# Reordering of the attention half of the window unit on the TensorEngine and ScalarEngine queues

A Trainium2 kernel in raw Bass, reviewed for correctness before it was run.

## The reference

~~~python
import numpy as np
import jax
import jax.numpy as jnp
def _softmax(x, axis=-1):
    return jax.nn.softmax(x, axis=axis)
def _gelu(x):
    return jax.nn.gelu(x, approximate=True)
def _silu(x):
    return jax.nn.silu(x)
def _sigmoid(x):
    return jax.nn.sigmoid(x)
def _layernorm(x, axis=-1, eps=1e-05):
    m = jnp.mean(x, axis=axis, keepdims=True)
    v = jnp.var(x, axis=axis, keepdims=True)
    return (x - m) / jnp.sqrt(v + eps)
def _scatter_add(tgt, idx, src, axis=0):
    return tgt.at[idx].add(src)
def _segment_sum(src, seg, n):
    return jax.ops.segment_sum(src, seg, n)
kernel_name = 'mk_adaln_d1_jaxref_r8_1e1e9a'
def setup_inputs(seed: int=0):
    np.random.seed(seed)
    _w = jnp.asarray
    def _L0_attn_setup():
        import jax, jax.numpy as jnp
        import numpy as np
        NUM_HEADS = 16
        def _heads(t, B, N, H, hd):
            return t.reshape(B, N, H, hd).transpose(0, 2, 1, 3)
        key = jax.random.key(seed)
        ks = jax.random.split(key, 9)
        B, N, D = (2, 256, 128)
        w = 0.02
        return {'x': jax.random.normal(ks[0], (B, N, D), dtype=jnp.float32), 'wq': jax.random.normal(ks[1], (D, D), dtype=jnp.float32) * w, 'bq': jax.random.normal(ks[2], (D,), dtype=jnp.float32) * w, 'wk': jax.random.normal(ks[3], (D, D), dtype=jnp.float32) * w, 'bk': jax.random.normal(ks[4], (D,), dtype=jnp.float32) * w, 'wv': jax.random.normal(ks[5], (D, D), dtype=jnp.float32) * w, 'bv': jax.random.normal(ks[6], (D,), dtype=jnp.float32) * w, 'wo': jax.random.normal(ks[7], (D, D), dtype=jnp.float32) * w, 'bo': jax.random.normal(ks[8], (D,), dtype=jnp.float32) * w}
    _L0_attn_in = _L0_attn_setup()
    def _L0_ffn_setup():
        import jax, jax.numpy as jnp
        import numpy as np
        DIM = 128
        DEPTH = 6
        HEADS = 16
        DIM_HEAD = 64
        WINDOW = 32
        INNER = HEADS * DIM_HEAD
        DIM_INNER = int(DIM * 4 * 2 / 3)
        QK_SCALE = 8.0
        def shift_tokens(t):
            a, s = jnp.split(t, 2, -1)
            s = jnp.pad(s, ((0, 0), (1, 0), (0, 0)))[:, :-1]
            return jnp.concatenate([a, s], -1)
        def l2norm(t):
            return t / jnp.maximum(jnp.linalg.norm(t, axis=-1, keepdims=True), 1e-12)
        def rotate_half(x):
            x1, x2 = jnp.split(x, 2, -1)
            return jnp.concatenate([-x2, x1], -1)
        def rotary_tables(n):
            half = jnp.arange(0, DIM_HEAD, 2, dtype=jnp.float32)
            inv_freq = 1.0 / 10000.0 ** (half / DIM_HEAD)
            t = jnp.arange(n, dtype=jnp.float32)
            freqs = t[:, None] * inv_freq[None, :]
            freqs = jnp.concatenate([freqs, freqs], -1)
            base_scale = (half + 0.4 * DIM_HEAD) / (1.4 * DIM_HEAD)
            power = (t - n // 2) / (WINDOW // 2)
            scale = base_scale[None, :] ** power[:, None]
            scale = jnp.concatenate([scale, scale], -1)
            return (freqs, scale)
        def local_attention(q, k, v):
            b, h, n, d = q.shape
            w = WINDOW
            nw = n // w
            bq = q.reshape(b, h, nw, w, d)
            bk = k.reshape(b, h, nw, w, d)
            bv = v.reshape(b, h, nw, w, d)
            def look(t):
                p = jnp.pad(t, ((0, 0), (0, 0), (1, 0), (0, 0), (0, 0)))
                return jnp.concatenate([p[:, :, :nw], p[:, :, 1:]], axis=3)
            bk2, bv2 = (look(bk), look(bv))
            seq = jnp.arange(n).reshape(nw, w)
            seq_p = jnp.pad(seq, ((1, 0), (0, 0)), constant_values=-1)
            jt = jnp.concatenate([seq_p[:nw], seq_p[1:]], axis=1)
            it = seq[:, :, None]
            jb = jt[:, None, :]
            mask = (it < jb) | (it > jb + w) | (jb == -1)
            sim = jnp.einsum('bhwie,bhwje->bhwij', bq, bk2) * QK_SCALE
            sim = jnp.where(mask, -jnp.finfo(sim.dtype).max, sim)
            attn = jax.nn.softmax(sim, -1)
            out = jnp.einsum('bhwij,bhwje->bhwie', attn, bv2)
            return out.reshape(b, h, n, d)
        def attn_layer(x, Wqkv, qs, ksc, Wo):
            b, n, _ = x.shape
            qkv = x @ Wqkv
            q, k, v = jnp.split(qkv, 3, -1)
            sh = lambda t: t.reshape(b, n, HEADS, DIM_HEAD).transpose(0, 2, 1, 3)
            q, k, v = (sh(q), sh(k), sh(v))
            q = l2norm(q) * qs
            k = l2norm(k) * ksc
            freqs, scale = rotary_tables(n)
            cos, sin = (jnp.cos(freqs), jnp.sin(freqs))
            q = q * cos * scale + rotate_half(q) * sin * scale
            inv = 1.0 / scale
            k = k * cos * inv + rotate_half(k) * sin * inv
            out = local_attention(q, k, v)
            out = out.transpose(0, 2, 1, 3).reshape(b, n, INNER)
            return out @ Wo
        def ffn_layer(x, g, bln, W1, b1, W2, b2):
            mu = x.mean(-1, keepdims=True)
            var = ((x - mu) ** 2).mean(-1, keepdims=True)
            xn = (x - mu) / jnp.sqrt(var + 1e-05) * g + bln
            hg = xn @ W1 + b1
            a, gate = jnp.split(hg, 2, -1)
            return a * jax.nn.gelu(gate, approximate=False) @ W2 + b2
        key = jax.random.key(seed)
        ks = jax.random.split(key, 8)
        B, N = (2, 256)
        init = lambda k, shape: jax.random.normal(k, shape, jnp.float32) * 0.02
        return {'x': jax.random.normal(ks[0], (B, N, DIM), jnp.float32), 'Wqkv': init(ks[1], (DEPTH, DIM, 3 * INNER)), 'q_scale': jnp.ones((DEPTH, DIM_HEAD), jnp.float32), 'k_scale': jnp.ones((DEPTH, DIM_HEAD), jnp.float32), 'Wo': init(ks[2], (DEPTH, INNER, DIM)), 'ln_g': jnp.ones((DEPTH, DIM), jnp.float32), 'ln_b': jnp.zeros((DEPTH, DIM), jnp.float32), 'W1': init(ks[3], (DEPTH, DIM, 2 * DIM_INNER)), 'b1': jnp.zeros((DEPTH, 2 * DIM_INNER), jnp.float32), 'W2': init(ks[4], (DEPTH, DIM_INNER, DIM)), 'b2': jnp.zeros((DEPTH, DIM), jnp.float32)}
    _L0_ffn_in = _L0_ffn_setup()
    _L0_c = _w((lambda *s: np.random.randn(*s).astype(np.float32) * 0.05)(8, 128))
    _L0_wmod = _w((lambda *s: np.random.randn(*s).astype(np.float32) * 0.05)(128, 6 * 128) * 128 ** (-0.5))
    _d = {'L0_attn_x': _L0_attn_in['x'], 'L0_attn_wq': _L0_attn_in['wq'], 'L0_attn_bq': _L0_attn_in['bq'], 'L0_attn_wk': _L0_attn_in['wk'], 'L0_attn_bk': _L0_attn_in['bk'], 'L0_attn_wv': _L0_attn_in['wv'], 'L0_attn_bv': _L0_attn_in['bv'], 'L0_attn_wo': _L0_attn_in['wo'], 'L0_attn_bo': _L0_attn_in['bo'], 'L0_ffn_Wqkv': _L0_ffn_in['Wqkv'], 'L0_ffn_q_scale': _L0_ffn_in['q_scale'], 'L0_ffn_k_scale': _L0_ffn_in['k_scale'], 'L0_ffn_Wo': _L0_ffn_in['Wo'], 'L0_ffn_ln_g': _L0_ffn_in['ln_g'], 'L0_ffn_ln_b': _L0_ffn_in['ln_b'], 'L0_ffn_W1': _L0_ffn_in['W1'], 'L0_ffn_b1': _L0_ffn_in['b1'], 'L0_ffn_W2': _L0_ffn_in['W2'], 'L0_ffn_b2': _L0_ffn_in['b2'], 'L0_c': _L0_c, 'L0_wmod': _L0_wmod}
    _x0 = _d['L0_attn_x']
    _d['L0_attn_x'] = jax.random.normal(jax.random.fold_in(jax.random.key(seed), 1), (8, 256, 128), dtype=_x0.dtype)
    del _x0
    return _d
def reference(L0_attn_x, L0_attn_wq, L0_attn_bq, L0_attn_wk, L0_attn_bk, L0_attn_wv, L0_attn_bv, L0_attn_wo, L0_attn_bo, L0_ffn_Wqkv, L0_ffn_q_scale, L0_ffn_k_scale, L0_ffn_Wo, L0_ffn_ln_g, L0_ffn_ln_b, L0_ffn_W1, L0_ffn_b1, L0_ffn_W2, L0_ffn_b2, L0_c, L0_wmod):
    def _L0_attn_ref(x, wq, bq, wk, bk, wv, bv, wo, bo):
        import jax, jax.numpy as jnp
        import numpy as np
        NUM_HEADS = 16
        def _heads(t, B, N, H, hd):
            return t.reshape(B, N, H, hd).transpose(0, 2, 1, 3)
        B, N, D = x.shape
        H = NUM_HEADS
        hd = D // H
        q = _heads(x @ wq.T + bq, B, N, H, hd)
        k = _heads(x @ wk.T + bk, B, N, H, hd)
        v = _heads(x @ wv.T + bv, B, N, H, hd)
        q2 = jnp.sum(q * q, axis=-1)
        k2 = jnp.sum(k * k, axis=-1)
        qk = jnp.einsum('bhid,bhjd->bhij', q, k)
        d2 = jnp.maximum(q2[..., :, None] + k2[..., None, :] - 2.0 * qk, 1e-12)
        attn = jax.nn.softmax(-jnp.sqrt(d2), axis=-1)
        out = jnp.einsum('bhij,bhjd->bhid', attn, v)
        out = out.transpose(0, 2, 1, 3).reshape(B, N, D)
        return out @ wo.T + bo
    def _L0_ffn_ref(x, Wqkv, q_scale, k_scale, Wo, ln_g, ln_b, W1, b1, W2, b2):
        import jax, jax.numpy as jnp
        import numpy as np
        DIM = 128
        DEPTH = 6
        HEADS = 16
        DIM_HEAD = 64
        WINDOW = 32
        INNER = HEADS * DIM_HEAD
        DIM_INNER = int(DIM * 4 * 2 / 3)
        QK_SCALE = 8.0
        def shift_tokens(t):
            a, s = jnp.split(t, 2, -1)
            s = jnp.pad(s, ((0, 0), (1, 0), (0, 0)))[:, :-1]
            return jnp.concatenate([a, s], -1)
        def l2norm(t):
            return t / jnp.maximum(jnp.linalg.norm(t, axis=-1, keepdims=True), 1e-12)
        def rotate_half(x):
            x1, x2 = jnp.split(x, 2, -1)
            return jnp.concatenate([-x2, x1], -1)
        def rotary_tables(n):
            half = jnp.arange(0, DIM_HEAD, 2, dtype=jnp.float32)
            inv_freq = 1.0 / 10000.0 ** (half / DIM_HEAD)
            t = jnp.arange(n, dtype=jnp.float32)
            freqs = t[:, None] * inv_freq[None, :]
            freqs = jnp.concatenate([freqs, freqs], -1)
            base_scale = (half + 0.4 * DIM_HEAD) / (1.4 * DIM_HEAD)
            power = (t - n // 2) / (WINDOW // 2)
            scale = base_scale[None, :] ** power[:, None]
            scale = jnp.concatenate([scale, scale], -1)
            return (freqs, scale)
        def local_attention(q, k, v):
            b, h, n, d = q.shape
            w = WINDOW
            nw = n // w
            bq = q.reshape(b, h, nw, w, d)
            bk = k.reshape(b, h, nw, w, d)
            bv = v.reshape(b, h, nw, w, d)
            def look(t):
                p = jnp.pad(t, ((0, 0), (0, 0), (1, 0), (0, 0), (0, 0)))
                return jnp.concatenate([p[:, :, :nw], p[:, :, 1:]], axis=3)
            bk2, bv2 = (look(bk), look(bv))
            seq = jnp.arange(n).reshape(nw, w)
            seq_p = jnp.pad(seq, ((1, 0), (0, 0)), constant_values=-1)
            jt = jnp.concatenate([seq_p[:nw], seq_p[1:]], axis=1)
            it = seq[:, :, None]
            jb = jt[:, None, :]
            mask = (it < jb) | (it > jb + w) | (jb == -1)
            sim = jnp.einsum('bhwie,bhwje->bhwij', bq, bk2) * QK_SCALE
            sim = jnp.where(mask, -jnp.finfo(sim.dtype).max, sim)
            attn = jax.nn.softmax(sim, -1)
            out = jnp.einsum('bhwij,bhwje->bhwie', attn, bv2)
            return out.reshape(b, h, n, d)
        def attn_layer(x, Wqkv, qs, ksc, Wo):
            b, n, _ = x.shape
            qkv = x @ Wqkv
            q, k, v = jnp.split(qkv, 3, -1)
            sh = lambda t: t.reshape(b, n, HEADS, DIM_HEAD).transpose(0, 2, 1, 3)
            q, k, v = (sh(q), sh(k), sh(v))
            q = l2norm(q) * qs
            k = l2norm(k) * ksc
            freqs, scale = rotary_tables(n)
            cos, sin = (jnp.cos(freqs), jnp.sin(freqs))
            q = q * cos * scale + rotate_half(q) * sin * scale
            inv = 1.0 / scale
            k = k * cos * inv + rotate_half(k) * sin * inv
            out = local_attention(q, k, v)
            out = out.transpose(0, 2, 1, 3).reshape(b, n, INNER)
            return out @ Wo
        def ffn_layer(x, g, bln, W1, b1, W2, b2):
            mu = x.mean(-1, keepdims=True)
            var = ((x - mu) ** 2).mean(-1, keepdims=True)
            xn = (x - mu) / jnp.sqrt(var + 1e-05) * g + bln
            hg = xn @ W1 + b1
            a, gate = jnp.split(hg, 2, -1)
            return a * jax.nn.gelu(gate, approximate=False) @ W2 + b2
        for i in range(DEPTH):
            x = attn_layer(shift_tokens(x), Wqkv[i], q_scale[i], k_scale[i], Wo[i]) + x
            x = ffn_layer(shift_tokens(x), ln_g[i], ln_b[i], W1[i], b1[i], W2[i], b2[i]) + x
        return x
    x = L0_attn_x
    mod = (_silu(L0_c) @ L0_wmod).reshape(L0_c.shape[0], 6, 1, -1)
    sa, ca, ga, sb, cb, gb = (mod[:, 0], mod[:, 1], mod[:, 2], mod[:, 3], mod[:, 4], mod[:, 5])
    ga = (2 * (ga >= 0) - 1) * jnp.maximum(jnp.abs(ga), 0.25)
    gb = (2 * (gb >= 0) - 1) * jnp.maximum(jnp.abs(gb), 0.25)
    h = _layernorm(x, axis=-1) * (1 + ca) + sa
    x = x + ga * _L0_attn_ref(h, L0_attn_wq, L0_attn_bq, L0_attn_wk, L0_attn_bk, L0_attn_wv, L0_attn_bv, L0_attn_wo, L0_attn_bo)
    h = _layernorm(x, axis=-1) * (1 + cb) + sb
    x = x + gb * _L0_ffn_ref(h, L0_ffn_Wqkv, L0_ffn_q_scale, L0_ffn_k_scale, L0_ffn_Wo, L0_ffn_ln_g, L0_ffn_ln_b, L0_ffn_W1, L0_ffn_b1, L0_ffn_W2, L0_ffn_b2)
    return x
_drawn_inputs = setup_inputs
def setup_inputs(seed=0):
    import zlib
    import numpy as np
    out = dict(_drawn_inputs(seed))
    spreads = {'L0_ffn_q_scale': (1.0, 0.6),
     'L0_ffn_k_scale': (1.0, 0.6),
     'L0_ffn_ln_g': (1.0, 0.6),
     'L0_ffn_ln_b': (0.0, 0.8),
     'L0_ffn_b1': (0.0, 0.8),
     'L0_ffn_b2': (0.0, 0.65)}
    factors = {'L0_attn_wq': 8.0,
     'L0_attn_bq': 8.0,
     'L0_attn_wk': 8.0,
     'L0_attn_bk': 8.0,
     'L0_attn_wv': 8.0,
     'L0_attn_bv': 8.0,
     'L0_attn_wo': 8.0,
     'L0_attn_bo': 8.0,
     'L0_ffn_W1': 7.415,
     'L0_ffn_W2': 7.279}
    for name, (base, spread) in spreads.items():
        noise = np.random.default_rng([zlib.crc32(name.encode()), seed]).standard_normal(out[name].shape)
        drawn = base * np.exp(spread * noise) if base else spread * noise
        out[name] = jnp.asarray(drawn.astype(out[name].dtype))
    for name, factor in factors.items():
        out[name] = (out[name] * factor).astype(out[name].dtype)
    return out
~~~

## The kernel before

This version passed the check below.

Parts that the change does not touch are left out, as marked.

~~~python
import concourse.bass as bass
from concourse import mybir
from contextlib import ExitStack
BATCH, TOKENS, DIM = 8, 256, 128
COLS = BATCH * TOKENS
TILES = TOKENS // 128
HEADS = 16
LAYERS = 6
DH = 64
PAIRS = HEADS // 2
WINDOW = 32
WINDOWS = TOKENS // WINDOW
INNER = HEADS * DH
FF = int(DIM * 4 * 2 / 3)
FFC = 3
FFP = [128, 128, FF - 256]
WA = 4 * INNER + 4
WF = 2 * FF + FFC * DIM + 2 * FFC + 3
QK_SCALE = 8.0
LN_EPS = 1e-5
def adaln_kernel(nc, xT, cT, wmod, w_att1, v_att1, w_att, w_ffn, c_f32, c_bf16, out):
    f32 = mybir.dt.float32
    bf16 = mybir.dt.bfloat16
    ALU = mybir.AluOpType
    ACT = mybir.ActivationFunctionType
    X = mybir.AxisListType.X
    ds = bass.ds
    ctx = ExitStack()
    with ctx:
        def sb(name, shape, dt=f32):
            return ctx.enter_context(nc.sbuf_tensor(name, shape, dt))
        def sem(name):
            return ctx.enter_context(nc.semaphore(name))
# ... lines 34 to 120 left out
        PAD = WINDOW + TOKENS
# ... lines 122 to 148 left out
        PS = [ctx.enter_context(nc.psum_tensor(f"ps{i}", [128, 512], f32)) for i in range(8)]
        pb, sbk, tb, ob = PS[0:2], PS[2:4], PS[4:6], PS[6:8]
        wb = PS[0:2] + PS[6:8]
        S = {}
# ... lines 153 to 160 left out
        sems("pads", "tab", "xs_in", "qk_mm", "raw_done", "cos_done", "swp_in0", "swp_in1", "sin_done", "sq_done",
             "add_done", "nrm_mm", "nrm_sd", "nrm_max", "rinv_done", "rq_mm", "rq_done", "kb_mm", "k_done",
             "v_mm", "v_raw", "v_in0", "v_in1",
             "s_mm", "sc_done", "mx_done", "sub_done", "exp_done", "rs_sum", "rs_done", "tr_mm", "tr_out",
             "pv_mm", "o_done", "y_mm", "x_done")
        sems("f_mean", "f_cent", "f_sq", "f_var", "f_sd", "f_rstd", "f_spread", "f_normed", "f_affine")
# ... lines 167 to 231 left out
        def _(sp):
# ... lines 233 to 245 left out
            def move_unit(H, slot, first, first_two):
                U = 2 * H + slot
# ... lines 248 to 283 left out
        def _(pe):
# ... lines 285 to 399 left out
                some(b_t, B, 1, 0, 1 - sa)
                some(a_scores, A, 3, 0)
                some(b_t, B, 1, 1, 1 - sa)
                some(a_v, A, 1, sa)
                some(a_scores, A, 3, 1)
                some(b_pv, B, 0, 1 - sa)
            dist_step(0, None, None, 0)
            dist_step(1, 0, None, 1)
            with pe.Fori(0, 3) as i2:
                dist_step(2 * i2 + 2, 2 * i2 + 1, 2 * i2, 0)
                dist_step(2 * i2 + 3, 2 * i2 + 2, 2 * i2 + 1, 1)
            dist_step(None, 7, 6, 0)
            dist_step(None, None, 7, 1)
            def ready1(pe):
                pe.wait_ge(S["b_x"], 2 * BATCH)
            ln_pe(pe, 1, xo, ready1, ln_c, ln_q, ln_rs)
            banks = [Bank() for _ in wb]
            def qk(U, j):
                w = (wq, wk)[j // 4]
                n = cur["banks"][j % 4]
                banks[n].take(pe, "raw_done", 8 * U + j + 1)
                for c in range(2):
                    i = pe.matmul(wb[n][:, TOKENS * c:TOKENS * c + TOKENS], w[:, 2 * (j % 4) + c, :],
                                  xs[cur["sa"]][:, WINDOW:PAD], start=True, stop=True)
                i.then_inc(S["qk_mm"], 1)
            def values(U, n):
                b = cur["banks"][n]
                banks[b].take(pe, "v_raw", 4 * U + n + 1)
                a = WINDOW + 128 * (n // 2)
                pe.matmul(wb[b][:, :], xs[cur["sa"]][:, a:a + 128], wv[:, n % 2, :], start=True, stop=True)\
                    .then_inc(S["v_mm"], 1)
            def norms(U, c):
                if c == 0:
                    pe.wait_ge(S["sq_done"], 4 * U + 4)
                    banks[0].take(pe, "nrm_sd", U + 1)
                for g in range(4):
                    i = pe.matmul(pb[0][32 * g:32 * g + 32, 0:TOKENS], slide[:, 30 - 2 * c:62 - 2 * c],
                                  raw[:, 4 * g + c, :], start=(c == 0), stop=(c == 3), skip_group_check=True)
                if c == 3:
                    i.then_inc(S["nrm_mm"], 1)
            def q_norms(U):
                pe.wait_ge(S["rinv_done"], U + 1)
                for t in range(TILES):
                    i = pe.transpose(tb[0][:, 128 * t:128 * t + 128], rinv[:, 128 * t:128 * t + 128], ident)
                i.then_inc(S["rq_mm"], 1)
            def k_norms(U, j):
                banks[j].take(pe, "k_done", 4 * U + j + 1)
                for c in range(2):
                    i = pe.matmul(wb[j][:, TOKENS * c:TOKENS * c + TOKENS], k_sel[:, 2 * j + c, :], rinv,
                                  start=True, stop=True)
                i.then_inc(S["kb_mm"], 1)
            def scores(U, t, slot, quarter):
                if quarter == 0:
                    if t == 0:
                        pe.wait_ge(S["add_done"], 4 * U + 4)
                        pe.wait_ge(S["k_done"], 4 * U + 4)
                        pe.wait_ge(S["rq_done"], U + 1)
                        pe.wait_ge(S[f"v_in{slot}"], 256 * cur["HB"] + 256)
                    if not isinstance(U, int) or 4 * U + 2 * t > 0:
                        pe.wait_ge(S["sc_done"], 4 * U + 2 * t)
                    for v in range(2):
                        pe.matmul(sbk[v][:, :], ident_b, rep(mask_b[t], 1, PAIRS), start=True, stop=False,
                                  skip_group_check=True)
                for c in (2 * quarter, 2 * quarter + 1):
                    for w in range(4):
                        W = 4 * t + w
                        for v in range(2):
                            p = slice(64 * v, 64 * v + 64)
                            i = pe.matmul(sbk[v][32 * w:32 * w + 32, 64 * c:64 * c + 64],
                                          qr[slot][p, c, 32 * W:32 * W + 32], kr[slot][p, c, 32 * W:32 * W + 64],
                                          start=False, stop=(c == PAIRS - 1), skip_group_check=True)
                if quarter == 3:
                    i.then_inc(S["s_mm"], 1)
            def transposes(U, t, step, src):
                for r in range(2):
                    if step:
                        pe.wait_ge(S["tr_out"], 8 * U + 2 * step + r - 1)
                    for c in range(4):
                        i = pe.transpose(tb[r][:, 128 * c:128 * c + 128], src[:, 4 * r + c, :], ident)
                    i.then_inc(S["tr_mm"], 1)
            def p_t(U, t):
                pe.wait_ge(S["exp_done"], 2 * U + t + 1)
                if t == 0:
                    pe.wait_ge(S["rq_done"], U + 1)
                transposes(U, t, (0, 1)[t], pr[t].rearrange("p (c v) j -> p c (v j)", v=2))
            def o_t(U, t):
                pe.wait_ge(S["o_done"], 4 * U + 2 * t + 2)
                transposes(U, t, (2, 3)[t], ow[t])
            def pv(U, t, slot, quarter):
                for c in (2 * quarter, 2 * quarter + 1):
                    for w in range(4):
                        for v in range(2):
                            p = slice(64 * v, 64 * v + 64)
                            i = pe.matmul(sbk[v][32 * w:32 * w + 32, 64 * c:64 * c + 64],
                                          pt[t][p, c, 32 * w:32 * w + 32],
                                          vw[slot][p, 4 * t + w, 64 * c:64 * c + 64], start=True, stop=True,
                                          skip_group_check=True)
                if quarter == 3:
                    i.then_inc(S["pv_mm"], 1)
            def out_proj(U):
                pe.wait_ge(S["tr_out"], 8 * U + 8)
                banks[3].take(pe, "x_done", U + 1)
                for c in range(PAIRS):
                    i = pe.matmul(wb[3][:, 0:TOKENS], wo[:, c, :], ot[:, c, :], start=(c == 0), stop=(c == PAIRS - 1))
                i.then_inc(S["y_mm"], 1)
            cur = {"banks": (0, 1, 2, 3)}
            def win_unit(HA, sa, HB, sb_):
                A, B = HA is not None, HB is not None
                UA, UB = 2 * HA + sa if A else None, 2 * HB + sb_ if B else None
                cur["sa"], cur["HB"] = sa, HB
                ua = UA if A else UB + 1
                for n in range(4):
                    banks[n].enter(("k_done", 4 * ua - 3 + n) if B else None)
                if A:
                    pe.wait_ge(S["xs_in"], 2 * UA + 2)
                def some(part, U, *steps):
                    if U is not None:
                        for n in steps:
                            part(U, n)
                def sc(t, *quarters):
                    if B:
                        for n in quarters:
                            scores(UB, t, sb_, n)
                def out(t, *quarters):
                    if B:
                        for n in quarters:
                            pv(UB, t, sb_, n)
                some(values, UA, 0)
                sc(0, 0, 1)
                some(qk, UA, 0)
                sc(0, 2, 3)
                some(qk, UA, 1)
                sc(1, 0, 1)
                some(qk, UA, 2)
                sc(1, 2, 3)
                some(qk, UA, 3, 4, 5, 6)
                some(p_t, UB, 0)
                some(qk, UA, 7)
                some(p_t, UB, 1)
                some(values, UA, 1)
                out(0, 0, 1)
                some(values, UA, 2)
                out(0, 2, 3)
                some(values, UA, 3)
                some(o_t, UB, 0)
                out(1, 0, 1)
                some(norms, UA, 0, 1)
                out(1, 2, 3)
                some(norms, UA, 2, 3)
                if B:
                    o_t(UB, 1)
                    out_proj(UB)
                if A:
                    if B:
                        pe.wait_ge(S["tr_out"], 8 * UB + 8)
                    q_norms(UA)
                    for j in range(4):
                        k_norms(UA, j)
            def layer(l, more):
                with pe.Fori(0, 3) as h:
                    H = 4 * l + h
                    win_unit(H, 1, H, 0)
                    win_unit(H + 1, 0, H, 1)
                win_unit(4 * l + 3, 1, 4 * l + 3, 0)
                def f_mean(n):
                    pe.wait_ge(S["fs_in"], 12 * l + 3 * n + 3)
                    if n >= 2:
                        pe.wait_ge(S["f_normed"], 4 * l + n - 1)
                    else:
                        pe.wait_ge(S["k_done"], 32 * l + 32)
                    pe.matmul(PS[n % 2][:, :], mean_w, blk(f_s, n), start=True, stop=True).then_inc(S["f_mean"], 1)
                def f_var(n):
                    pe.wait_ge(S["f_sq"], 4 * l + n + 1)
                    if n:
                        pe.wait_ge(S["f_sd"], 4 * l + n)
                    for t in range(4):
                        i = pe.matmul(PS[6][:, 4 * n + t:4 * n + t + 1], f_q[:, 512 * n + 128 * t:512 * n + 128 * t + 128],
                                      mean_w[:, 0:1], start=True, stop=True)
                    i.then_inc(S["f_var"], 1)
                def f_spread(n):
                    pe.wait_ge(S["f_rstd"], 4 * l + n + 1)
                    for t in range(4):
                        i = pe.matmul(PS[n % 2][:, 128 * t:128 * t + 128],
                                      f_rs[:, 4 * n + t:4 * n + t + 1].broadcast_to([128, 128]), ident,
                                      start=True, stop=True)
                    i.then_inc(S["f_spread"], 1)
                U = 8 * l + 7
                cur["HB"] = 4 * l + 3
                banks[3].enter(("k_done", 4 * U + 4))
                f_mean(0)
                f_mean(1)
                for n in range(4):
                    scores(U, 0, 1, n)
                f_var(0)
                for n in range(4):
                    scores(U, 1, 1, n)
                f_var(1)
                f_spread(0)
                f_spread(1)
                p_t(U, 0)
                p_t(U, 1)
                f_mean(2)
                for n in range(4):
                    pv(U, 0, 1, n)
                f_var(2)
                o_t(U, 0)
                for n in range(4):
                    pv(U, 1, 1, n)
                f_spread(2)
                o_t(U, 1)
                out_proj(U)
                pe.wait_ge(S["wf_in"], 16 * l + 16)
                def hidden(n):
                    pe.wait_ge(S["f_affine"], 4 * l + n + 1)
                    for j in range(FFC):
                        m = FFP[j]
                        k = 3 * n + j
                        if k >= 2:
                            pe.wait_ge(S["hh_done"], 12 * l + k - 1)
                        for g in range(2):
                            c = FF * g + 128 * j
                            pe.matmul(PS[2 + 2 * (k % 2) + g][0:m, :], w1[:, c:c + m], blk(f_q, n),
                                      start=True, stop=True).then_inc(S["h_mm"], 1)
                def down(n):
                    if n >= 2:
                        pe.wait_ge(S["xf_done"], 4 * l + n - 1)
                    if n == 0:
                        pe.wait_ge(S["f_normed"], 4 * l + 3)
                    for j in range(FFC):
                        m = FFP[j]
                        pe.wait_ge(S["hh_done"], 12 * l + 3 * n + j + 1)
                        i = pe.matmul(PS[7 * (n % 2)][:, :], w2[0:m, j, :], hh[n % 2][j][0:m, :],
                                      start=(j == 0), stop=(j == FFC - 1))
                    i.then_inc(S["y2_mm"], 1)
                def project(*js):
                    if more:
                        for j in js:
                            qk(8 * l + 8, j)
                hidden(0)
                f_mean(3)
                hidden(1)
                f_var(3)
                down(0)
                f_spread(3)
                hidden(2)
                if more:
                    cur["sa"], cur["banks"] = 0, (1, 2, 1, 2)
                    banks[0].enter(("xf_done", 4 * l + 3))
                    banks[1].enter(("f_normed", 4 * l + 4))
                    banks[2].enter(("f_sd", 4 * l + 4))
                    banks[3].enter(("xf_done", 4 * l + 4))
                    pe.wait_ge(S["wa_in"], 16 * l + 32)
                    pe.wait_ge(S["xs_in"], 16 * l + 18)
                project(0, 1)
                down(1)
                project(2, 3)
                hidden(3)
                project(4, 5)
                down(2)
                project(6, 7)
                down(3)
                if more:
                    for n in range(4):
                        values(8 * l + 8, n)
                    for n in range(4):
                        norms(8 * l + 8, n)
                    q_norms(8 * l + 8)
                    for j in range(4):
                        k_norms(8 * l + 8, j)
                    cur["banks"] = (0, 1, 2, 3)
            pe.wait_ge(S["wa_in"], 16)
            win_unit(0, 0, None, None)
            with pe.Fori(0, LAYERS - 1) as l:
                layer(l, True)
            layer(LAYERS - 1, False)
        @block.vector
        def _(dve):
            chain = [0]
            def step(ins):
                chain[0] += 1
# ... lines 680 to 881 left out
            def win_unit(HA, sa, HB, sb_, b):
                A, B = HA is not None, HB is not None
                UA, UB = 2 * HA + sa if A else None, 2 * HB + sb_ if B else None
                pro = not B
                if B:
                    scale_max(UB, 0, sb_)
                    scale_max(UB, 1, sb_)
                if A:
                    cos_part(UA, 0, sa, pro)
                    cos_part(UA, 1, sa, pro)
                if B:
                    row_sums(UB, 0)
                if A:
                    sin_part(HA, sa, 0)
                if B:
                    row_sums(UB, 1)
                if A:
                    sin_part(HA, sa, 1)
                    cos_part(UA, 2, sa, pro)
                if B:
                    o_norm(UB, 0)
                if A:
                    cos_part(UA, 3, sa, pro)
                    sin_part(HA, sa, 2)
                if B:
                    o_norm(UB, 1)
                if A:
                    sin_part(HA, sa, 3)
                    norm_inv(UA)
                if B:
                    residual(UB, b)
                if A:
                    q_inv(UA, sa)
                    if not pro:
                        dve.wait_ge(S["s_mm"], 2 * UA - 2)
                    for j in range(4):
                        k_scale(UA, j, sa)
            def layer(l, more):
                with dve.Fori(0, 3) as h:
                    H = 4 * l + h
# ... lines 922 to 935 left out
                U = 8 * l + 7
# ... lines 937 to 1008 left out
        def _(act):
# ... lines 1010 to 1025 left out
            def a_sqrt(U, slot, first, last):
                for cc in range(first, last):
                    act.wait_ge(S["a_cl"], 32 * U + 8 * cc + 8)
                    d = dist[slot][:, 4 * cc:4 * cc + 4, :, :]
                    nc.scalar.activation(d, d, ACT.Sqrt).then_inc(S["a_sqrt"], 1)
                if last == 4:
                    nc.scalar.activation(dmin_r[slot], dmin[slot], ACT.Sqrt).then_inc(S["a_sqrt"], 1)
            def b_exp(U, h, slot):
                if h == 0:
                    act.wait_ge(S["a_sqrt"], 5 * U + 5)
                    if not isinstance(U, int) or U > 0:
                        act.wait_ge(S["b_ri"], 4 * U)
                for t in range(TILES):
                    k = 2 * h + t
                    d = dist[slot][:, h, t, :]
                    nc.scalar.activation(d, d, ACT.Exp, scale=-1.0, bias=dmin_r[slot][:, k:k + 1],
                                         accum_out=rsum1[:, k:k + 1]).then_inc(S["b_exp"], 1)
            def b_pa(U, h):
                    act.wait_ge(S["b_t"], 16 * U + h + 1)
                    if h % 4 == 1 and (not isinstance(U, int) or 4 * U + h // 4 >= 2):
                        act.wait_ge(S["b_pv"], 4 * U + h // 4 - 1)
                    nc.scalar.activation(pt1[:, h % 8, :, :], tb[1][:, :].rearrange("p (a t) -> p a t", a=2), ACT.Copy)\
                        .then_inc(S["b_pa"], 1)
            def b_o(U, cc):
                act.wait_ge(S["b_pv"], 4 * U + cc + 1)
                if not isinstance(U, int) or 4 * U + cc >= 2:
                    act.wait_ge(S["b_on"], 4 * U + cc - 1)
                nc.scalar.activation(osb1[cc % 2], ob[0][:, 0:TOKENS], ACT.Copy).then_inc(S["b_o"], 1)
            def dist_step(A, B, C, sa):
                def some(part, U, *args):
                    if U is not None:
                        part(U, *args)
                def exp(*heads):
                    for h in heads:
                        some(b_exp, B, h, 1 - sa)
                def pa(U, *heads):
                    for h in heads:
                        some(b_pa, U, h)
                if sa == 0:
                    some(a_h, A, 0)
                some(a_sq, A, 0)
                pa(C, 9)
                some(a_sqrt, B, 1 - sa, 0, 1)
                some(a_sq, A, 1)
                pa(C, 11)
                some(a_sq, A, 2)
                some(b_o, C, 1)
                some(a_sqrt, B, 1 - sa, 1, 2)
                pa(C, 13)
                some(a_sq, A, 3)
                some(a_sqrt, B, 1 - sa, 2, 3)
                pa(C, 15)
                some(a_sqrt, B, 1 - sa, 3, 4)
                exp(0, 1)
                some(b_o, C, 2)
                exp(2, 3, 4)
                pa(B, 1)
                exp(5, 6)
                pa(B, 3)
                some(b_o, C, 3)
                exp(7, 8, 9)
                pa(B, 5)
                exp(10, 11)
                pa(B, 7)
                exp(12, 13)
                some(b_o, B, 0)
                exp(14, 15)
                if sa == 0 and A is not None:
                    a_h(A + 1, 1)
            dist_step(0, None, None, 0)
            dist_step(1, 0, None, 1)
            with act.Fori(0, 3) as i2:
                dist_step(2 * i2 + 2, 2 * i2 + 1, 2 * i2, 0)
                dist_step(2 * i2 + 3, 2 * i2 + 2, 2 * i2 + 1, 1)
            dist_step(None, 7, 6, 0)
            dist_step(None, None, 7, 1)
            ln_act(act, 1, ln_c, ln_q, ln_sd, xi, lambda b: mod[:, 4, b:b + 1], lambda b: mod[:, 3, b:b + 1])
            cur = {"banks": (0, 1, 2, 3)}
            def shift_in(U, b, slot, prologue):
                if not prologue:
                    act.wait_ge(S["qk_mm"], 8 * U - 8)
                nc.scalar.activation(xs[slot][0:64, WINDOW:PAD], xi[0:64, ds(b * TOKENS, TOKENS)], ACT.Copy)\
                    .then_inc(S["xs_in"], 1)
                nc.scalar.activation(xs[slot][64:128, WINDOW + 1:PAD], xi[64:128, ds(b * TOKENS, TOKENS - 1)], ACT.Copy)\
                    .then_inc(S["xs_in"], 1)
            def v_out(H, n, slot, prologue):
                U = 2 * H + slot
                act.wait_ge(S["v_mm"], 4 * U + n + 1)
                if n == 0 and not prologue:
                    act.wait_ge(S[f"v_in{1 - slot}"], 256 * H + 256 * slot)
                nc.scalar.activation(vraw[:, n // 2, n % 2, :], wb[cur["banks"][n]][:, :], ACT.Copy).then_inc(S["v_raw"], 1)
            def raw_out(U, j, prologue):
                act.wait_ge(S["qk_mm"], 8 * U + j + 1)
                if j == 0 and not prologue:
                    act.wait_ge(S["nrm_mm"], U)
                nc.scalar.activation(raw[:, 2 * j:2 * j + 2, :],
                                     wb[cur["banks"][j % 4]][:, :].rearrange("p (c t) -> p c t", c=2), ACT.Copy).then_inc(S["raw_done"], 1)
            def squares(H, slot, g):
                act.wait_ge(S["cos_done"], 4 * (2 * H + slot) + g + 1)
                act.wait_ge(S[f"swp_in{g % 2}"], 256 * H + 128 * slot + 64 * (g // 2) + 64)
                r4 = raw[:, 4 * g:4 * g + 4, :]
                nc.scalar.activation(r4, r4, ACT.Square).then_inc(S["sq_done"], 1)
            def norm_sqrt(U):
                act.wait_ge(S["nrm_mm"], U + 1)
                act.wait_ge(S["nrm_max"], U)
                nc.scalar.activation(nrm, pb[0][:, 0:TOKENS], ACT.Sqrt).then_inc(S["nrm_sd"], 1)
            def exps(U, t):
                act.wait_ge(S["sub_done"], 2 * U + t + 1)
                nc.scalar.activation(pr[t], pr[t], ACT.Exp).then_inc(S["exp_done"], 1)
            def tr_out(U, t, step, dst):
                for r in range(2):
                    act.wait_ge(S["tr_mm"], 8 * U + 2 * step + r + 1)
                    nc.scalar.activation(dst[:, 4 * r:4 * r + 4, :], tb[r][:, :].rearrange("p (c t) -> p c t", c=4),
                                         ACT.Copy).then_inc(S["tr_out"], 1)
            def p_out(U, t):
                tr_out(U, t, t, pt[t])
            def o_out(U, t):
                if t == 0:
                    act.wait_ge(S["y_mm"], U)
                tr_out(U, t, 2 + t, ot[:, :, 128 * t:128 * t + 128])
            def win_unit(HA, sa, HB, sb_, b):
                A, B = HA is not None, HB is not None
                UA, UB = 2 * HA + sa if A else None, 2 * HB + sb_ if B else None
                pro = not B
                if A:
                    shift_in(UA, b, sa, pro)
                    v_out(HA, 0, sa, pro)
                    raw_out(UA, 0, pro)
                    raw_out(UA, 1, pro)
                    raw_out(UA, 2, pro)
                if B:
                    exps(UB, 0)
                if A:
                    raw_out(UA, 3, pro)
                    raw_out(UA, 4, pro)
                    raw_out(UA, 5, pro)
                    raw_out(UA, 6, pro)
                    squares(HA, sa, 0)
                    raw_out(UA, 7, pro)
                if B:
                    exps(UB, 1)
                    p_out(UB, 0)
                    p_out(UB, 1)
                if A:
                    v_out(HA, 1, sa, pro)
                    squares(HA, sa, 1)
                    v_out(HA, 2, sa, pro)
                    v_out(HA, 3, sa, pro)
                    squares(HA, sa, 2)
                if B:
                    o_out(UB, 0)
                if A:
                    squares(HA, sa, 3)
                    norm_sqrt(UA)
                if B:
                    o_out(UB, 1)
            act.wait_ge(S["affine"], 16)
            act.wait_ge(S["pads"], 8)
            def layer(l, more):
                with act.Fori(0, 3) as h:
                    H = 4 * l + h
                    win_unit(H, 1, H, 0, 2 * h + 1)
                    win_unit(H + 1, 0, H, 1, 2 * h + 2)
                win_unit(4 * l + 3, 1, 4 * l + 3, 0, 7)
                def f_shift(n):
                    act.wait_ge(S["x_done"], 8 * l + 2 * n + 2)
                    if n == 0:
                        act.wait_ge(S["k_done"], 32 * l + 32)
                    s3 = blk(f_s, n).rearrange("p (b t) -> p b t", b=2)
                    x3 = blk(xi, n).rearrange("p (b t) -> p b t", b=2)
                    nc.scalar.activation(s3[0:64, :, :], x3[0:64, :, :], ACT.Copy).then_inc(S["fs_in"], 1)
                    nc.scalar.activation(s3[64:128, :, 1:TOKENS], x3[64:128, :, 0:TOKENS - 1], ACT.Copy)\
                        .then_inc(S["fs_in"], 1)
                    nc.scalar.activation(s3[64:128, :, 0:1], xs[0][64:128, 0:2].unsqueeze(2), ACT.Copy)\
                        .then_inc(S["fs_in"], 1)
                def f_square(n):
                    act.wait_ge(S["f_cent"], 4 * l + n + 1)
                    nc.scalar.activation(blk(f_q, n), blk(f_c, n), ACT.Square).then_inc(S["f_sq"], 1)
                def f_sqrt(n):
                    act.wait_ge(S["f_var"], 4 * l + n + 1)
                    nc.scalar.activation(f_sd[:, 4 * n:4 * n + 4], PS[6][:, 4 * n:4 * n + 4], ACT.Sqrt, bias=eps_col)\
                        .then_inc(S["f_sd"], 1)
                def f_scale(n):
                    act.wait_ge(S["f_normed"], 4 * l + n + 1)
                    nc.scalar.activation(blk(f_q, n), blk(f_c, n), ACT.Identity, scale=ln_g, bias=ln_b)\
                        .then_inc(S["f_affine"], 1)
                def gelu(n):
                    for j in range(FFC):
                        m = FFP[j]
                        k = 3 * n + j
                        act.wait_ge(S["h_mm"], 24 * l + 2 * k + 2)
                        if n:
                            act.wait_ge(S["hh_done"], 12 * l + k - 2)
                        nc.scalar.activation(gl[j][0:m, :], PS[3 + 2 * (k % 2)][0:m, :], ACT.Gelu, bias=b1g[0:m, j:j + 1])\
                            .then_inc(S["gl_done"], 1)
                U = 8 * l + 7
                f_shift(0)
                f_shift(1)
                f_square(0)
                f_square(1)
                f_shift(2)
                exps(U, 0)
                exps(U, 1)
                f_sqrt(0)
                f_sqrt(1)
                p_out(U, 0)
                p_out(U, 1)
                act.wait_ge(S["wf_in"], 16 * l + 16)
                f_scale(0)
                f_scale(1)
                f_square(2)
                f_sqrt(2)
                o_out(U, 0)
                f_scale(2)
                o_out(U, 1)
                f_shift(3)
                gelu(0)
                f_square(3)
                gelu(1)
                f_sqrt(3)
                f_scale(3)
                H = 4 * l + 4
                def raws(*js):
                    if more:
                        for j in js:
                            raw_out(2 * H, j, True)
                if more:
                    act.wait_ge(S["xf_done"], 4 * l + 1)
                    shift_in(2 * H, 0, 0, True)
                    cur["banks"] = (1, 2, 1, 2)
                gelu(2)
                raws(0, 1, 2, 3)
                gelu(3)
                raws(4, 5, 6, 7)
                if more:
                    for n in range(4):
                        v_out(H, n, 0, True)
                        squares(H, 0, n)
                    norm_sqrt(2 * H)
                    cur["banks"] = (0, 1, 2, 3)
                    act.wait_ge(S["xf_done"], 4 * l + 4)
            win_unit(0, 0, None, None, 0)
            with act.Fori(0, LAYERS - 1) as l:
                layer(l, True)
            layer(LAYERS - 1, False)
        @block.gpsimd
        def _(pool):
            def b_rw(U, cc):
                pool.wait_ge(S["b_ri"], 4 * U + cc + 1)
                pool.wait_ge(S["b_r"], 4 * U + cc)
                nc.gpsimd.tensor_tensor(rinv_w.rearrange("p t (u n) -> p t u n", u=4),
                                        rep(rinv1[:, cc, :, :].rearrange("p u t -> p t u"), 3, 32),
                                        ones_w.rearrange("p (t u n) -> p t u n", t=1, u=4).broadcast_to([128, TILES, 4, 32]),
                                        ALU.mult).then_inc(S["b_rw"], 1)
            with pool.Fori(0, BATCH) as U:
                for cc in range(4):
                    b_rw(U, cc)
            pool.wait_ge(S["affine"], 16)
            for s in range(2):
                nc.gpsimd.memset(xs[s][:, 0:WINDOW + 1], 0.0).then_inc(S["pads"], 1)
                nc.gpsimd.memset(kr[s][:, :, 0:WINDOW], 0.0).then_inc(S["pads"], 1)
            def add(U, g, slot):
                pool.wait_ge(S["cos_done"], 4 * U + g + 1)
                pool.wait_ge(S["sin_done"], 4 * U + g + 1)
                dst = qr[slot][:, 4 * g:4 * g + 4, :] if g < 2 else k0[:, 4 * g - 8:4 * g - 4, :]
                nc.gpsimd.tensor_tensor(dst, dst, swp[g % 2], ALU.add).then_inc(S["add_done"], 1)
            def sub(U, t):
                pool.wait_ge(S["mx_done"], 2 * U + t + 1)
                nc.gpsimd.tensor_tensor(pr[t], pr[t], rep(mx[t], 2, 2 * WINDOW), ALU.subtract)\
                    .then_inc(S["sub_done"], 1)
            def win_unit(UA, sa, UB):
                A, B = UA is not None, UB is not None
                if B:
                    sub(UB, 0)
                    sub(UB, 1)
                if A:
                    for g in range(4):
                        add(UA, g, sa)
            def tables(l):
                pool.wait_ge(S["wa_in"], 16 * l + 16)
                for j in range(4):
                    nc.gpsimd.tensor_tensor(qk_tab[:, j, :], rot[:, j, :], qk_vec[:, j:j + 1].broadcast_to([128, TOKENS]), ALU.mult)\
                        .then_inc(S["tab"], 1)
            def layer(l, more):
                with pool.Fori(0, 3) as i2:
                    U = 8 * l + 2 * i2
                    win_unit(U + 1, 1, U)
                    win_unit(U + 2, 0, U + 1)
# ... lines 1314 to 1359 left out
def kernel(**inputs):
# ... lines 1361 to 1401 left out
    args = [nc.dram_tensor(n, a.shape, _mybir.dt.from_np(a.dtype), kind="ExternalInput").ap() for n, a in arrays.items()]
    out = nc.dram_tensor("out", (DIM, COLS), _mybir.dt.float32, kind="ExternalOutput").ap()
# ... lines 1404 to 1407 left out
~~~

## The change

The change interleaves the attention part of unit B more finely with the projections of unit A. The first row tile's probabilities are transposed and copied out early, so its P·V product can run between the last q/k projections instead of waiting for the second tile's exponentials. An explicit wait on `tr_out` covers the copy of `pt[0]` that P·V reads. The ScalarEngine order is rearranged to match, with `p_out(UB, 0)`, `squares(HA, sa, 1)` and `o_out(UB, 0)` all issued earlier.

~~~diff
--- before.py
+++ after.py
@@ -531,18 +531,21 @@
                 some(qk, UA, 1)
                 sc(1, 0, 1)
                 some(qk, UA, 2)
                 sc(1, 2, 3)
-                some(qk, UA, 3, 4, 5, 6)
+                some(qk, UA, 3, 4)
                 some(p_t, UB, 0)
+                some(qk, UA, 5)
+                if B:
+                    pe.wait_ge(S["tr_out"], 8 * UB + 2)
+                some(qk, UA, 6)
+                out(0, 0, 1)
                 some(qk, UA, 7)
+                out(0, 2, 3)
                 some(p_t, UB, 1)
-                some(values, UA, 1)
-                out(0, 0, 1)
-                some(values, UA, 2)
-                out(0, 2, 3)
+                some(values, UA, 1, 2)
+                some(o_t, UB, 0)
                 some(values, UA, 3)
-                some(o_t, UB, 0)
                 out(1, 0, 1)
                 some(norms, UA, 0, 1)
                 out(1, 2, 3)
                 some(norms, UA, 2, 3)
@@ -1157,25 +1160,29 @@
                     exps(UB, 0)
                 if A:
                     raw_out(UA, 3, pro)
                     raw_out(UA, 4, pro)
+                if B:
+                    p_out(UB, 0)
+                if A:
                     raw_out(UA, 5, pro)
                     raw_out(UA, 6, pro)
                     squares(HA, sa, 0)
-                    raw_out(UA, 7, pro)
                 if B:
                     exps(UB, 1)
-                    p_out(UB, 0)
+                if A:
+                    raw_out(UA, 7, pro)
+                    squares(HA, sa, 1)
+                if B:
                     p_out(UB, 1)
                 if A:
                     v_out(HA, 1, sa, pro)
-                    squares(HA, sa, 1)
                     v_out(HA, 2, sa, pro)
-                    v_out(HA, 3, sa, pro)
-                    squares(HA, sa, 2)
                 if B:
                     o_out(UB, 0)
                 if A:
+                    v_out(HA, 3, sa, pro)
+                    squares(HA, sa, 2)
                     squares(HA, sa, 3)
                     norm_sqrt(UA)
                 if B:
                     o_out(UB, 1)
~~~

## The check

The check is the build for the chip, then a run in the instruction-level simulator with its race detector on. The run must end, and the outputs must be finite and agree with the reference within bounds. The ways it can end:

A. it passes
B. a data race: two accesses to the same memory (SBUF, PSUM or DRAM) that nothing orders, a PSUM bank conflict among them
C. a semaphore race: a wait that different increments can meet, or an increment or clear that is not ordered with a wait and can change what the wait sees
D. deadlock or hang: instructions wait on each other for ever, whether the build finds the cycle, the simulator stops, or the run times out
E. NaN or inf turns up in an output or on the way
F. wrong values: finite, but they differ from the reference by more than the check allows
G. a read of memory that was never written or still holds another tile's data, or an access out of bounds
H. the build refuses the kernel: no space, an operand or instruction that the hardware rules do not allow, or a check of the builder such as low-precision accumulation
I. the chip stops the program with an error

## The review, before the run

**PSUM banks `sbk` (PS[2], PS[3]): the place that deserves the least trust.** `scores(U, 0)`, `scores(U, 1)`, `pv(U, 0)` and `pv(U, 1)` all write the same two banks, across all 128 partitions and 512 columns. VectorE's `scale_max(U, t)` empties them, with two `sc_done` increments per tile. `scores` guards its reuse with `pe.wait_ge(S["sc_done"], 4 * U + 2 * t)`. `pv` contains no wait at all and depends on what the TensorEngine waited for earlier.

Before the change, `p_t(UB, 1)` stood ahead of `out(0, 0, 1)`. Its `exp_done >= 2U+2` traces back through `sub_done` 2U+2 and `mx_done` 2U+2 to `scale_max(U, 1)`. The scores of tile 1 had therefore left `sbk` before `pv(U, 0)` overwrote them.

After the change, the waits between `scores(UB, 1)` and `out(0, 0, 1)` are these:
- `p_t(UB, 0)` waits for `exp_done >= 2U+1`, which leads to `sub_done` 2U+1 and `mx_done` 2U+1. That covers `scale_max(U, 0)` only.
- `tr_out >= 8*UB + 2` means `p_out(UB, 0)`. Ahead of it on ScalarE are `exps(UB, 0)` and `raw_out` 0 to 4, and `raw_out` waits on `qk_mm` (and `nrm_mm` for j = 0).
- `qk(UA, 3..6)` wait on the previous occupants of their banks: `raw_done` up to 8UA+3 for this unit, or the previous unit's `k_done`.

None follows `scale_max(UB, 1)`. The first ScalarE instruction that does is `squares(HA, sa, 0)`, through `cos_done`, and it now sits after `p_out(UB, 0)`. `qk(UA, 7)` waits only for `raw_done` 8UA+4, so quarters 2 and 3 are uncovered as well.

With U = 0, PE needs `exp_done` 1 and `tr_out` 2, while `sc_done` 4 is never required before `pv(0, 0)`. The TensorEngine write and the VectorE read of PS[2]/PS[3] are unordered. The Trainium skill's "PSUM — Partial Sum Buffer" page also makes simultaneous access to one bank and quadrant by two engines a collision. In time, VectorE will usually be done, since the subtract, exp, transposes and copies take longer than two PSUM reads. That is no ordering for a race detector. A `sc_done >= 4*UB + 4` wait before `out(0, 0, 1)` would close it.

**`pt[0]`, `pt[1]`.** `pv(U, 0)` reads `pt[0]` after the new `tr_out` 8U+2 wait. `pv(U, 1)` follows `o_t(U, 0)`, whose step 2 waits for 8U+3 and 8U+4. Safe.

**`tb` (PS[4], PS[5]).** `p_t(UB, 1)` still waits for 8U+1 and 8U+2, and `o_t` for the following counts. Order and totals of `tr_mm` and `tr_out` are unchanged at eight per unit. Safe.

**`pv(U, 0)` result before `pv(U, 1)`.** `o_t(UB, 0)` waits for `o_done` 4U+2 and still precedes `out(1, 0, 1)`. Safe.

**`wb` banks.** Takes per bank keep their order, among them `values` 0, `qk` 0 and 4 and `norms` on bank 0; `qk` 1, 5 and `values` 1 on bank 1; likewise for banks 2 and 3. Safe.

**`raw` and `squares`.** `squares(…, 1)` moves earlier but keeps its `cos_done` and `swp_in1` waits. `sq_done` and `v_raw` are still incremented in index order. Safe.

**Deadlock.** `p_out(UB, 0)` needs `p_t(UB, 0)`, issued before `qk` 5. `raw_out` 5 and 6 find their matmuls issued. `raw_out` 7 needs `qk` 7, which needs `raw_done` 8UA+4, already passed. `p_out(UB, 1)` follows `exps(UB, 1)`. `o_out(UB, 0)` before `v_out` 3 matches `o_t(UB, 0)` before `values` 3. `o_done` depends on `cos_part(UA, 2)`, whose raws 4 and 5 are already out. No cycle was found.

**Prologue with B absent.** The new wait is under `if B:`, and the remaining orders agree.

**Numerics and shapes.** No operand changes.

Chances: A 10%, B 83%, C 2%, D 2%, E 0.5%, F 1.5%, G 0.5%, H 0.3%, I 0.2%.

Forecast: B.

## The result

The version failed with a data race.

~~~text
PsumBankConflict: PSUM bank conflict (core 0): PE WRITE(ps2) and the earlier DVE READ(ps2) both use PSUM bank 2, partitions 0-31, and nothing orders them: the earlier instruction is DVE instruction #740 and engine PE is only synchronized with DVE instructions through #739. Two engines may not access one 2048-byte PSUM bank within the same 32-partition quadrant at the same time, reads included and whether or not their bytes overlap (here partitions 0-127 on DVE and 0-31 on PE): the bank is one single-ported RAM per partition and the hardware does not arbitrate. On trn2 the NEFF runs to completion and NRT reports TRAINIUM_NC_ERROR_TYPE_PSUM_COLLISION (NRT_EXEC_COMPLETED_WITH_ERR, code 1004), a colliding read can return corrupted data and a colliding Activation or DVE write is mostly dropped; measured for every pairing of a PE write, an Activation read or write and a DVE read or write in one block, clean across quadrants and across banks. Order the two with a semaphore wait, or put them on different banks. (neuron-cc's scheduler fences such pairs, in a pass concourse does not run; Tile serializes the accesses to each PSUM bank.)
Prior Instruction I-6896 : DVE TensorTensor wait:S[s_mm]>=R[DVE_tmp_6893] out=[dt.float32@arena_set+30592:[[37000, 128], [128, 8], [1, 64]]] in=[dt.float32@ps2_set:[[512, 128], [1, 512]], dt.float32@arena_set+8528:[[37000, 128], [2, 8], [0, 64]]] op=AluOpType.mult  update:S[sc_done]++1
Current Instruction I-2283 :  PE Matmult out=[dt.float32@ps2_set:[[512, 32], [1, 64]]] in=[dt.float32@arena_set+21376:[[37000, 64], [1, 64]], dt.float32@arena_set+31712:[[37000, 64], [1, 32]]] start_tensor_calc=True stop_tensor_calc=True tile_size=(64, 32) tile_position=(0, 0) 
~~~

## The repair

A later version passed the same check. Against the failing version:

~~~diff
--- before.py
+++ after.py
@@ -531,18 +531,19 @@
                 some(qk, UA, 1)
                 sc(1, 0, 1)
                 some(qk, UA, 2)
                 sc(1, 2, 3)
                 some(qk, UA, 3, 4)
                 some(p_t, UB, 0)
                 some(qk, UA, 5)
                 if B:
                     pe.wait_ge(S["tr_out"], 8 * UB + 2)
+                    pe.wait_ge(S["sc_done"], 4 * UB + 4)
                 some(qk, UA, 6)
                 out(0, 0, 1)
                 some(qk, UA, 7)
                 out(0, 2, 3)
                 some(p_t, UB, 1)
                 some(values, UA, 1, 2)
                 some(o_t, UB, 0)
                 some(values, UA, 3)
                 out(1, 0, 1)
~~~

## Why

**The fault.** The change moves `out(0, 0, 1)` and `out(0, 2, 3)` ahead of `some(p_t, UB, 1)` in the TensorEngine's `win_unit`. `out` calls `pv`, which writes `sbk[v]`, that is PS[2] and PS[3]. Those are the banks that `scores(UB, 1)` has just filled and that VectorE must read first. `pv` has no wait of its own.

**What ordered it before.** `p_t(UB, 1)` contains `pe.wait_ge(S["exp_done"], 2 * U + t + 1)`, which for t = 1 is 2U+2. `exps(U, 1)` waits for `sub_done` 2U+2, and GPSIMD's `sub(U, 1)` waits for `mx_done` 2U+2. That chain leads back to VectorE's work on tile 1; the body of `scale_max` is not printed, so the place of `mx_done` after the reads is inferred, and the pass of the earlier version agrees with it. It protected `sbk` without any line in `pv` saying so.

**What remained.** Between `sc(1, 2, 3)` and `out(0, 0, 1)` the failing version has three kinds of wait.
- `p_t(UB, 0)` waits for `exp_done` 2U+1, which reaches `mx_done` 2U+1, tile 0 only. It also waits for `rq_done` U+1, which `scores(UB, 0)` had already waited for.
- `tr_out >= 8 * UB + 2` means `p_out(UB, 0)`. The ScalarE instructions of this unit ahead of it wait on nothing that follows VectorE's tile 1.
- The bank waits of `qk` 3 to 6 concern the `wb` banks.

`sc_done` counts two per tile. `scores` shows this: tile 1 waits for 4U+2, and tile 0 of the next unit waits for 4U+4. No wait before `out(0, 0, 1)` requires 4U+4.

**The message.** The current instruction is a matmul with start and stop both true, 64 contraction rows, 32 output partitions and 64 columns at the start of `ps2`. Of the printed matmuls on PS[2], `scores` uses `start=False` for its products, its mask matmul covers the whole bank and `hidden` writes 512 columns, so this is a `pv` matmul with v = 0, w = 0, c = 0. The prior instruction is a VectorE multiply that waits on `s_mm`, reads `ps2` and raises `sc_done`. PE is synchronized with VectorE through #739, and the read is #740. This fits an order that ends with tile 0's maximum and a read that opens tile 1. The body of `scale_max` is not shown, so the identity of #739 is inferred.

**The repair.** The single added line `pe.wait_ge(S["sc_done"], 4 * UB + 4)` removes the fault. The increment is attached to the reading instruction, as the message shows with `update:S[sc_done]++1`. The full count therefore means both reads of tile 1 have completed. The wait stands ahead of all four quarters of `pv(UB, 0)` in PE's stream, and matmuls run in program order, so it covers them in PS[3] as well as PS[2]. It is a real ordering, not a silencing of the check, and the repaired version passed.

**Unrelated lines.** The `tr_out >= 8 * UB + 2` wait protects `pt[0]` and stays. The ScalarE reordering, the moved `values`, `o_t` and `qk(UA, 7)` all stay in the passing version. The last unit of `layer` still issues both `p_t` calls before its first `pv` and was never exposed.

**Not settled.** The message does not say which trip or which call of `win_unit` failed. The run reported only `ps2`. That `ps3` has the same gap follows from the code.

## On a chip

Yes, if the two overlap in time: the tool message and the Trainium skill's "PSUM — Partial Sum Buffer" page both say that a PE write and a VectorE read in one bank and quadrant raise a collision error (status 1004) and can corrupt the read. The transposes, copies and projections in between may let VectorE finish first in most runs, but nothing enforces that, and no chip run is shown.

## The review in hindsight

The review was right in letter, banks, engines and cause. The deciding step was to notice that "`pv` contains no wait at all and depends on what the TensorEngine waited for earlier". It then rebuilt that inherited order from the old code: `p_t(UB, 1)` to `exp_done` 2U+2, `sub_done`, `mx_done` and `scale_max(U, 1)`.

It then listed the waits left between `scores(UB, 1)` and the moved `out(0, 0, 1)`, and showed that each one listed reaches tile 0 at most. The list left out `rq_done` in `p_t(UB, 0)` and, on ScalarE, the waits of `shift_in` and `v_out(HA, 0)`; none of these reaches tile 1 either. It did not accept the new `tr_out` wait as covering more than `pt[0]`.

It also weighed the likely timing and set it aside with "That is no ordering for a race detector". The wait it proposed, `sc_done >= 4*UB + 4` before `out(0, 0, 1)`, is the one the passing version added.

## What to carry to other kernels

When an instruction is moved earlier past another, list every wait inside the one it passes, and ask which buffers that wait was protecting besides the obvious one. Do this for the destination as well as the inputs: a wait added for the operand being read does not by itself show that the PSUM bank being overwritten has been emptied, unless the chain behind it leads back to the bank's last reader. A helper that holds no waits takes its ordering from its place in the queue, so a reorder must restate whatever part of that ordering it loses, as was done here with a wait on the semaphore that the bank's reading instructions raise.
